# A change to a kernel

A Trainium2 kernel in raw Bass. Each change is traced through the code before it is run; then its result is given, and at the end why.

## The inputs

The reference program's inputs, by name, type and shape:

~~~text
L0_attn_x: float32 [8, 1024, 256]
L0_attn_Wq: float32 [16, 256, 64]
L0_attn_Wk: float32 [16, 256, 64]
L0_attn_Wv: float32 [16, 256, 64]
L0_attn_Wp: float32 [1024, 256]
L0_attn_bp: float32 [256]
L0_attn_rel_table: float32 [33, 16]
L0_ffn_W_r: float32 [256, 256]
L0_ffn_W_k: float32 [256, 256]
L0_ffn_W_v: float32 [256, 256]
L0_ffn_mu_r: float32 [256]
L0_ffn_mu_k: float32 [256]
~~~

## The kernel

This version passes the check below. Parts that the changes do not touch are left out, as marked.

~~~python
from contextlib import ExitStack
from math import log
import concourse.bass as bass
from concourse import mybir
P = 128
B, T, C, H, D = 8, 1024, 256, 16, 64
NBUCKET, MAX_REL = 33, 16
KT = C // P
NB = T // P
NPAIR = H // 2
# ... lines 11 to 17 stand in the diff
MASKED = -3.0e38
EPS = 1e-5
# ... lines 20 to 22 left out
VW = 2 * (D + 1) + 2 * D
# ... lines 24 to 27 left out
ALU = mybir.AluOpType
ACT = mybir.ActivationFunctionType
# ... lines 30 to 51 stand in the diff
         [(5, 256, 512, 0, True)], [(6, 384, 512, 0, True)], [(7, 0, 512, 0, False)], [(7, 512, 512, 0, True)]]
NF = len(FILLS)
NT = len(TILES)
# ... lines 55 to 58 left out
class Span:
    def __init__(self, lo, hi):
        self.lo, self.hi = lo, hi
        self.has = {}
# ... lines 63 to 65 left out
    def before(self, name):
        found = set()
        for n in range(self.lo, self.hi):
            at, back, hit = NAMES.index(name) - 1, 0, None
            while n - back >= -LEAD and hit is None:
# ... lines 71 to 74 left out
                else:
                    at -= 1
            found.add(hit)
        assert len(found) == 1
# ... lines 79 to 89 stand in the diff
    with ExitStack() as ctx:
# ... lines 91 to 94 left out
        def sem(name):
            return ctx.enter_context(nc.semaphore(name))
        o_dram = nc.dram_tensor("o_scratch", [B * T, H * D], F32, kind="Internal").ap()
        band_dram = nc.dram_tensor("band_scratch", [2, H, P * ROW], F32, kind="Internal").ap()
        ident = sb("ident", [P, P], F32)
# ... lines 100 to 134 left out
        row_max = [sb(f"row_max{c}", [P, P], F32) for c in range(2)]
# ... lines 136 to 139 left out
        probs_f32 = sb("probs_f32", [P, 2, 1024], F32)
# ... lines 141 to 150 left out
        x2 = [sb(f"x2_{k}", [P, C], F32) for k in range(2)]
# ... lines 152 to 155 left out
        k_act = sb("k_act", [P, KT, P], F32)
# ... lines 157 to 159 left out
        max_ps = ps("max_ps", [P, 2, 512])
        misc = [ps(f"misc{k}", [P, 512]) for k in range(2)]
        weights_in, small_in = sem("weights_in"), sem("small_in")
        table_in, band_out, band_in = sem("table_in"), sem("band_out"), sem("band_in")
        pool_setup, top_ready, top_reduced = sem("pool_setup"), sem("top_ready"), sem("top_reduced")
        vec_setup, split_hi, split_lo = sem("vec_setup"), sem("split_hi"), sem("split_lo")
# ... lines 166 to 172 stand in the diff
        v_in = [sem(f"v_in{k}") for k in range(2)]
        shift_ready = [sem(f"shift_ready{c}") for c in range(2)]
        shift_in = [[sem(f"shift_in{c}_{k}") for k in range(2)] for c in range(2)]
        filled, fill_used = sem("filled"), sem("fill_used")
        max_ready = sem("max_ready")
        scored, score_biased, exp_done = sem("scored"), sem("score_biased"), sem("exp_done")
        hi_done, lo_done_dve, lo_done_pool = sem("hi_done"), sem("lo_done_dve"), sem("lo_done_pool")
# ... lines 180 to 182 left out
        o_cur_in, x_res_in, oT_ready = sem("o_cur_in"), sem("x_res_in"), sem("oT_ready")
        y_ready, x2_ready, x2T_ready = sem("y_ready"), sem("x2_ready"), sem("x2T_ready")
        carried, delta_ready, mixed_ready = sem("carried"), sem("delta_ready"), sem("mixed_ready")
        gate_ready, relu_ready = sem("gate_ready"), sem("relu_ready")
        k_act_ready, z_ready = sem("k_act_ready"), sem("z_ready")
        out_ready, out_stored = sem("out_ready"), sem("out_stored")
        ln_bufs, ln_sems = {}, {}
# ... lines 190 to 195 left out
        def wait(eng, semaphore, value):
            if isinstance(value, int) and value <= 0:
                return
            eng.wait_ge(semaphore, value)
        def plain(eng):
            eng.nop(nofuse=True)
        def freed(name, n):
# ... lines 203 to 205 left out
            if name[0] in "qk":
                return proj_lo, 4 * k - 3 + ("q0", "q1", "k0", "k1").index(name) if name != "rk" else k
            if name in ("v0", "v1"):
# ... lines 209 to 216 stand in the diff
            else:
# ... lines 218 to 251 left out
        def _(sp):
# ... lines 253 to 271 left out
            def load_shift(m, par, ahead, c):
                side, _ = parity(m, par, ahead)
                held(shift_ready[c], 2 * m + par + ahead + 1)
                for h in range(2):
                    sp.dma_start(q_low[side][D:D + 1, h, c * 512:(c + 1) * 512],
                                 shift_row[c][4 * h:4 * h + 4, :]).then_inc(shift_in[c][side], 16)
            def load_values(m, par):
                n = 2 * m + par
                side, _ = parity(m, par, 1)
                held(v_ready, 4 * (m + par + 1))
                held(full["o3"], n)
                sp.dma_start(v_pair[side][:], v_calc[:, :, side, :]).then_inc(v_in[side], 16)
            def store_chunk(m, par, back, c):
# ... lines 285 to 287 left out
                if not isinstance(m, int):
                    pair, batch = sp.snap(pair), sp.snap(batch)
                for k in range(2 * c, 2 * c + 2):
                    held(o_ready[k], n + 1)
# ... lines 292 to 298 stand in the diff
                sp.dma_start(o_cur[:], o_rows[g]).then_inc(o_cur_in, 16)
            def load_residual(g):
                held(x2_ready, g)
                sp.dma_start(x_res[:], x_rows[g]).then_inc(x_res_in, 16)
# ... lines 303 to 305 left out
            def store_out(g):
                held(out_ready, g + 1)
                sp.dma_start(out_rows[g], out_sb[:]).then_inc(out_stored, 16)
# ... lines 309 to 326 left out
            for span in ALL_SPANS:
                def body(m, par, has=span.has):
                    n = 2 * m + par
                    if has["xt"]:
                        load_head(n + HEAD_LEAD)
                    if has["att"]:
                        load_shift(m, par, 0, 1)
                    if has["prev"]:
# ... lines 335 to 354 stand in the diff
        def _(pe):
            def opened(name, n, span):
                before = span.before(name)
                semaphore, value = (xt_lo, NB - 1 + BANK[name]) if before is None else freed(before[0], n - before[1])
                pe.wait_ge(semaphore, value)
                return misc[BANK[name]]
# ... lines 361 to 398 left out
            def score(m, par, ahead, t):
                n = 2 * m + par + ahead
                side, count = parity(m, par, ahead)
                c, j, col, width = TILES[t]
                if t == 0:
# ... lines 404 to 413 stand in the diff
                    pe.matmul(tile[:, h, 0:width], k_both[side][:, h, j * P:(j + 1) * P],
# ... lines 415 to 418 left out
            def fill(m, par, f, heads):
                n = 2 * m + par + 1
                side, _ = parity(m, par, 1)
# ... lines 422 to 427 stand in the diff
                    for h in range(2):
# ... lines 429 to 431 left out
                for i, key, width, col, diagonal in FILLS[f]:
                    if diagonal:
                        window = min(width, WIN)
                        for h in range(2):
                            last = pe.matmul(max_ps[:, h, col + width - window:col + width], ident_bf[:],
# ... lines 437 to 457 stand in the diff
                    for h in range(2):
                        at = (2 * e + h) * (D + 1)
                        for j in range(i + 1):
# ... lines 461 to 468 left out
                            last = pe.matmul(bank[:, at:at + D + 1], low, v_high, start=False, stop=j == i)
                last.then_inc(full[name], 1)
# ... lines 471 to 477 stand in the diff
                    last = pe.transpose(bank[:, j * P:(j + 1) * P], o_cur[:, c * P:(c + 1) * P], ident[:])
                last.then_inc(full[name], 1)
            def tail_project(n, span):
                pe.wait_ge(oT_ready, 2 * (n - PROJ_LAG + 1))
                bank = opened("proj", n, span)
                for c in range(H * D // P):
# ... lines 484 to 496 stand in the diff
                for i in range(KT):
                    for k in range(KT):
# ... lines 499 to 501 left out
            def tail_value(n, span):
                pe.wait_ge(k_act_ready, n - FFN_LAG + 1)
                bank = opened("ffn", n, span)
                for k in range(KT):
                    last = pe.matmul(bank[:, 0:C], k_act[:, k, :], wv_sb[:, k, :], start=k == 0, stop=k == KT - 1)
                last.then_inc(full["ffn"], 1)
# ... lines 508 to 512 left out
            for span in ALL_SPANS:
                def body(m, par, span=span, has=span.has):
                    n = 2 * m + par
                    late = m + 1
                    pairs, ring = late % 4 * 2 * P, late // 4 % 2 * T
                    if has["qkv"] and not isinstance(m, int):
                        pairs, ring = pe.snap(pairs), pe.snap(ring)
                    pair = pairs + par * P
# ... lines 521 to 603 stand in the diff
            def high_part(name, m, par):
                n = 2 * m + par
                side, count = parity(m, par, LEAD)
                act.wait_ge(full[name], finished(name, n))
                if name == "q0":
                    wait(act, spread_in[side], 16 * 12 * (count - 1))
                half = int(name[1])
                nc.scalar.copy(qk_hi["qk".index(name[0])][side][:, half * 512:(half + 1) * 512],
                               misc[BANK[name]][:]).then_inc(proj_hi, 1)
# ... lines 613 to 616 left out
            def values_high(name, m, par):
# ... lines 618 to 620 left out
                if name == "v0" and par == 0:
                    for side in range(2):
                        wait(act, v_in[side], 16 * (m + 1))
                dst = v_calc[:, first:first + 2, :, 0:2 * (D + 1)].rearrange("p i a (h d) -> p (i a) h d", h=2)
                nc.scalar.copy(dst[:, :, :, 0:D], misc[BANK[name]][:].rearrange("p (i h d) -> p i h d", h=2, d=D)
                               ).then_inc(v_hi, 1)
# ... lines 627 to 633 stand in the diff
                                     scale=-1.0 / SHIFT_UNIT).then_inc(shift_ready[c], 1)
            def exponential(m, par, ahead, t):
                n = 2 * m + par + ahead
                c, j, col, width = TILES[t]
                if t in TILE_BIAS:
                    act.wait_ge(score_biased, NBIAS * n + biased_before(t))
# ... lines 640 to 647 stand in the diff
                                     scale=score_unit[:]).then_inc(exp_done, 1)
            def high_probs(m, par, ahead, t):
# ... lines 650 to 652 left out
                if t == 0:
                    wait(act, full["o1"], n)
                if t == 4:
                    wait(act, full["o3"], n)
# ... lines 657 to 663 stand in the diff
            def tail_outputs(name, n):
# ... lines 665 to 687 stand in the diff
            for span in ALL_SPANS:
# ... lines 689 to 697 stand in the diff
                        high_probs(m, par, 0, 3)
                    if has["qkv"]:
                        high_part("q0", m, par)
                    if has["att"]:
# ... lines 702 to 755 stand in the diff
            def statistics(name, src, k, loaded, value):
                bn, mv = ln_bufs[name][:2]
                stats, aggr, _, normed = ln_sems[name]
# ... lines 759 to 790 left out
            def low_probs(m, par, ahead, t):
                n = 2 * m + par + ahead
                c, j, col, width = TILES[t]
                at = PT1[j] if c else PT0[j]
                high, low = ((probs1 if c else probs0)[:, a, at:at + 2 * width].rearrange("p (h t) -> p h t", h=2)
                             for a in range(2))
                dve.wait_ge(hi_done, NT * n + t + 1)
                dve.tensor_tensor(low, score_ps[t % 2][:, :, 0:width], high, ALU.subtract).then_inc(lo_done_dve, 1)
# ... lines 799 to 808 left out
            def join_maxima(m, par, ahead):
                n = 2 * m + par + ahead
                dve.wait_ge(fill_used, NF * (n + 1))
                both = row_max[1][:, 0:8].rearrange("p (h i) -> p h i", h=2)
                dve.tensor_tensor(both, both, row_max_a[:], ALU.max).then_inc(max_ready, 1)
            def add_bias(m, par, ahead, t, heads):
                n = 2 * m + par + ahead
                first, start, width = TILE_BIAS[t]
                dve.wait_ge(scored, NT * n + t + 1)
                at = score_ps[t % 2][:, :, first:first + width]
                dve.tensor_tensor(at, at, bandT[:, bass.ds(heads, 2), start:start + width],
                                  ALU.add).then_inc(score_biased, 1)
            def outputs(k, m, par, back):
# ... lines 822 to 828 left out
                dve.tensor_tensor(o_stage[:, 2 * k:2 * k + 2].rearrange("p i h d -> p (i h) d"), src[:, :, 0:D],
                                  inv_sum[k][:].rearrange("p (a o) -> p a o", o=1).to_broadcast([P, 4, D]),
                                  ALU.mult).then_inc(o_ready[k], 1)
            def projected(n):
                g = n - PROJ_LAG
                dve.wait_ge(full["proj"], g + 1)
# ... lines 835 to 841 stand in the diff
                    for k in range(KT):
                        dve.scalar_tensor_tensor(mixed[:, i, k, :], delta[:, k, :], mu_sb[:, i, k:k + 1],
                                                 x2T[:, k, 0:P], ALU.mult, ALU.add).then_inc(mixed_ready, 1)
# ... lines 845 to 849 left out
                dve.scalar_tensor_tensor(z[:], gate[:], 1.0, misc[BANK["ffn"]][:, 0:C], ALU.add,
                                         ALU.mult).then_inc(z_ready, 1)
# ... lines 852 to 945 left out
            for span in ALL_SPANS:
                def body(m, par, has=span.has):
                    n = 2 * m + par
                    heads = m % 4 * 4 + par * 2
# ... lines 950 to 1027 stand in the diff
                        head_low(n + HEAD_LEAD, slot, misc[BANK["xt"]])
# ... lines 1029 to 1036 stand in the diff
        def _(pool):
            def low_probs(m, par, ahead, t):
                n = 2 * m + par + ahead
                c, j, col, width = TILES[t]
# ... lines 1041 to 1075 stand in the diff
                pool.wait_ge(ln_sems["z"][3], g + 1)
                pool.tensor_tensor(out_sb[:], x2[par][:], out_sb[:], ALU.add).then_inc(out_ready, 1)
            pool.memset(ident[:], 0.0).then_inc(pool_setup, 1)
# ... lines 1079 to 1089 left out
            pool.wait_ge(top_ready, 1)
            pool.partition_all_reduce(top_all[:], top[:], P, bass.bass_isa.ReduceOp.max).then_inc(top_reduced, 1)
# ... lines 1092 to 1120 stand in the diff
    import concourse.bacc as bacc
# ... lines 1122 to 1144 left out
~~~

## The check

Each version is built for the chip and then run in the instruction-level simulator with its race detector on. The run must end, and the outputs must be finite and agree with the reference within bounds. A version can fail by a data race, a semaphore race, a deadlock, NaN or inf, wrong values, a read of memory that it has not written, or a refusal by the build. The simulator fills memory that was never written with NaN and refuses most reads of bytes that still belong to an earlier tile.

## Change 1, to the kernel above

~~~diff
--- before.py
+++ after.py
@@ -11,7 +11,7 @@
 N = B * NPAIR
 G = B * NB
 LEAD, HEAD_LEAD = 2, NB + 2
-OT_LAG, PROJ_LAG, FFN_LAG = NPAIR, NPAIR + 1, NPAIR + 2
+PROJ_LAG, MIX_LAG, FFN_LAG = NPAIR, NPAIR + 1, NPAIR + 2
 RING = 2 * T
 WIN = P + MAX_REL
 ROW = WIN + P
@@ -30,22 +30,22 @@
 AX = mybir.AxisListType
 F32, F16, BF16, I32 = mybir.dt.float32, mybir.dt.float16, mybir.dt.bfloat16, mybir.dt.int32
 RANGES = {"att": (0, N), "prev": (1, N + 1), "next": (-1, N - 1), "qkv": (-LEAD, N - LEAD),
-          "xt": (-LEAD, G - HEAD_LEAD), "ot": (OT_LAG, G + OT_LAG), "proj": (PROJ_LAG, G + PROJ_LAG),
+          "xt": (-LEAD, G - HEAD_LEAD), "proj": (PROJ_LAG, G + PROJ_LAG), "mix": (MIX_LAG, G + MIX_LAG),
           "ffn": (FFN_LAG, G + FFN_LAG)}
-TASKS = [("o2", 0, "prev"), ("proj", 1, "proj"), ("o3", 0, "prev"), ("q0", 1, "qkv"), ("o0", 0, "att"),
-         ("ffn", 1, "ffn"), ("q1", 0, "qkv"), ("o1", 1, "att"), ("k0", 1, "qkv"), ("mt0", 0, "next"),
-         ("k1", 0, "qkv"), ("x2t", 1, "proj"), ("v0", 0, "qkv"), ("ot0", 1, "ot"), ("v1", 0, "qkv"),
-         ("xt", 1, "xt"), ("ot1", 0, "ot"), ("rk", 1, "proj")]
+TASKS = [("o2", 0, "prev"), ("v0", 1, "qkv"), ("o3", 0, "prev"), ("q0", 1, "qkv"), ("ffn", 0, "ffn"),
+         ("o0", 1, "att"), ("q1", 0, "qkv"), ("k0", 1, "qkv"), ("o1", 0, "att"), ("ot0", 1, "proj"),
+         ("k1", 0, "qkv"), ("x2t", 1, "mix"), ("v1", 1, "qkv"), ("ot1", 0, "proj"), ("proj", 0, "proj"),
+         ("xt", 1, "xt"), ("rk", 0, "mix")]
 BANK = {name: bank for name, bank, _ in TASKS}
 PART = {name: part for name, _, part in TASKS}
 NAMES = [name for name, _, _ in TASKS]
-SPANS = ([(n, n + 1) for n in range(-2, 2)] + [(2, 8), (8, 9), (9, 10), (10, 54), (54, 62)]
+SPANS = ([(n, n + 1) for n in range(-2, 2)] + [(2, 8), (8, 9), (9, 10), (10, 54), (54, 55), (55, 56), (56, 62)]
          + [(n, n + 1) for n in range(62, G + FFN_LAG)])
 TILES = ([(0, j, P * j, 512 - P * j) for j in range(4)]
          + [(1, j, max(0, P * j - 512), 512 - max(0, P * j - 512)) for j in range(8)])
 PT0 = [0, 1024, 1792, 2304]
 PT1 = [0, 1024, 2048, 3072, 4096, 5120, 5888, 6400]
-POOL_TILES = (0, 2, 4, 6, 8, 10)
+POOL_TILES = (4, 6, 7, 8, 10)
 TILE_BIAS = {**{t: (0, 0, WIN) for t in (0, 1, 2, 8, 9, 10)}, 3: (0, 0, P), 11: (0, 0, P), 7: (0, P, MAX_REL)}
 FILLS = [[(0, 0, 128, 0, True), (6, 0, 384, 128, False)], [(1, 0, 256, 0, True), (5, 0, 256, 256, False)],
          [(2, 0, 384, 0, True), (4, 0, 128, 384, False)], [(3, 0, 512, 0, True)], [(4, 128, 512, 0, True)],
@@ -79,11 +79,13 @@
         return found.pop()
 ALL_SPANS = [Span(lo, hi) for lo, hi in SPANS]
 def finished(name, n):
-    return n + {"o2": 0, "o3": 0, "o0": 1, "o1": 1, "mt0": 2, "mt1": 1, "xt": HEAD_LEAD + 1, "ot0": 1 - OT_LAG,
-                "ot1": 1 - OT_LAG, "ffn": 1 - FFN_LAG, "proj": 1 - PROJ_LAG, "x2t": 1 - PROJ_LAG,
-                "rk": 1 - PROJ_LAG}.get(name, LEAD + 1)
+    return n + {"o2": 0, "o3": 0, "o0": 1, "o1": 1, "mt0": 2, "mt1": 2, "xt": HEAD_LEAD + 1, "ot0": 1 - PROJ_LAG,
+                "ot1": 1 - PROJ_LAG, "proj": 1 - PROJ_LAG, "x2t": 1 - MIX_LAG, "rk": 1 - MIX_LAG,
+                "ffn": 1 - FFN_LAG}.get(name, LEAD + 1)
 def biased_before(t):
     return sum(1 for k in TILE_BIAS if k <= t)
+def lows_before(t, pool):
+    return sum(1 for k in range(t + 1) if (k in POOL_TILES) == pool)
 def parity(m, par, ahead):
     return (par + ahead) % 2, m + (par + ahead) // 2 + 1
 def build(nc, x, wqkv, wp, bp, table, w_r, w_k, w_v, mu_r, mu_k, out):
@@ -166,7 +168,7 @@
         ident_ready, ones_ready = sem("ident_ready"), sem("ones_ready")
         x0_in, x0_stats, x0_aggr, x0_root, x0_ready = (
             sem("x0_in"), sem("x0_stats"), sem("x0_aggr"), sem("x0_root"), sem("x0_ready"))
-        full = {name: sem(f"full_{name}") for name in NAMES + ["mt1"]}
+        full = {name: sem(f"full_{name}") for name in NAMES + ["mt0", "mt1"]}
         xh_in, xh_ready, xt_hi, xt_lo = sem("xh_in"), sem("xh_ready"), sem("xt_hi"), sem("xt_lo")
         proj_hi, proj_lo, v_hi, v_ready = sem("proj_hi"), sem("proj_lo"), sem("v_hi"), sem("v_ready")
         spread_in = [sem(f"spread_in{k}") for k in range(2)]
@@ -209,8 +211,10 @@
                 return v_ready, 2 * k - 1 + int(name[1])
             if name in ("ot0", "ot1"):
                 return oT_ready, 2 * k - 1 + int(name[2])
-            return {"proj": y_ready, "ffn": z_ready, "mt0": shift_ready[0], "x2t": x2T_ready, "xt": xt_lo,
+            return {"proj": y_ready, "ffn": z_ready, "x2t": x2T_ready, "xt": xt_lo,
                     "rk": relu_ready}[name], k
+        def copy_of(par, t):
+            return probs_f32[:, (par * lows_before(NT - 1, True) + lows_before(t, True) - 1) % 2]
         def rolled(eng, span, body):
             if span.hi - span.lo == 1:
                 body(span.lo // 2, span.lo % 2)
@@ -292,7 +296,7 @@
                 sp.dma_start(o_pairs[batch, pair][:, 4 * c:4 * c + 4, :],
                              o_stage[:, 4 * c:4 * c + 4].rearrange("p i h d -> p i (h d)")).then_inc(o_stored[c], 16)
             def load_outputs(n):
-                g = n - OT_LAG
+                g = n - PROJ_LAG
                 for c in range(2):
                     held(o_stored[c], 16 * n if not isinstance(n, int) or n < N else 16 * N)
                 held(full["ot1"], g)
@@ -335,20 +339,19 @@
                         store_chunk(m, par, 1, 1)
                     if has["next"] and par == 0:
                         load_values(m, par)
-                    if has["ot"]:
+                    if has["proj"]:
                         load_outputs(n)
+                        load_residual(n - PROJ_LAG)
+                    if has["next"]:
+                        load_shift(m, par, 1, 0)
                     if has["att"]:
                         store_chunk(m, par, 0, 0)
-                    if has["ot"]:
-                        load_residual(n - OT_LAG)
-                    if has["next"]:
-                        load_shift(m, par, 1, 0)
+                    if has["ffn"]:
+                        store_out(n - FFN_LAG)
                     if has["qkv"]:
                         spread_pair(m, par)
                     if has["next"] and par == 1:
                         load_values(m, par)
-                    if has["ffn"]:
-                        store_out(n - FFN_LAG)
                 rolled(sp, span, body)
             held(out_stored, 16 * G)
         @block.tensor
@@ -404,10 +407,12 @@
                     pe.wait_ge(spread_in[side], 16 * 12 * count)
                 if t in (0, 4):
                     pe.wait_ge(shift_in[c][side], 32 * count)
-                if t % 2:
-                    wait(pe, lo_done_dve, NT // 2 * n + t // 2)
+                if (t - 2) % NT in POOL_TILES:
+                    wait(pe, exp_done, NT * n + t - 1)
                 else:
-                    wait(pe, exp_done, NT * n + t - 1)
+                    per_pair = lows_before(NT - 1, False)
+                    wait(pe, lo_done_dve, per_pair * n + lows_before(t - 2, False) if t > 1 else
+                         per_pair * (n - 1) + lows_before(NT + t - 2, False))
                 tile = score_ps[t % 2]
                 cols = slice(512 * c + col, 512 * (c + 1))
                 for h in range(2):
@@ -422,6 +427,8 @@
                 if f == 0:
                     pe.wait_ge(proj_hi, 4 * (n + 1))
                     wait(pe, shift_ready[1], n)
+                elif f == 4:
+                    pe.wait_ge(shift_ready[0], n + 1)
                 else:
                     pe.wait_ge(fill_used, NF * n + f)
                 for i, key, width, col, diagonal in FILLS[f][::-1]:
@@ -437,21 +444,20 @@
                                              band_bf[:, bass.ds(heads + h, 1), WIN - window:WIN].rearrange(
                                                  "p o j -> p (o j)"), start=False, stop=True)
                 last.then_inc(filled, 1)
-            def transpose_maxima(c, n, span):
+            def transpose_maxima(c, n):
                 if c == 0:
                     pe.wait_ge(fill_used, NF * (n + 1) + 4)
-                    pe.transpose(opened("mt0", n, span)[:, 0:P], row_max[0][:], ident[:]).then_inc(full["mt0"], 1)
                 else:
-                    pe.wait_ge(max_ready, n + 1)
-                    pe.transpose(max_ps[:, 0, 0:P], row_max[1][:], ident[:]).then_inc(full["mt1"], 1)
+                    pe.wait_ge(max_ready, n + 2)
+                pe.transpose(max_ps[:, 0, 0:P], row_max[c][:], ident[:]).then_inc(full[f"mt{c}"], 1)
             def weigh_values(k, m, par, back, span):
                 n = 2 * m + par - back
                 name = f"o{k}"
                 side, count = parity(m, par, -back)
                 if k == 0:
                     pe.wait_ge(v_in[side], 16 * count)
-                pe.wait_ge(lo_done_dve, NT // 2 * n + (1, 2, 5, 6)[k])
-                pe.wait_ge(lo_done_pool, NT // 2 * n + (1, 2, 5, 6)[k])
+                for lows, pool in ((lo_done_dve, False), (lo_done_pool, True)):
+                    wait(pe, lows, lows_before(NT - 1, pool) * n + lows_before((1, 3, 9, 11)[k], pool))
                 bank = opened(name, n + back, span)
                 for e in range(2):
                     i = 2 * k + e
@@ -471,7 +477,7 @@
             def tail_transpose(name, n, span):
                 half = int(name[2])
                 if half == 0:
-                    pe.wait_ge(o_cur_in, 16 * (n - OT_LAG + 1))
+                    pe.wait_ge(o_cur_in, 16 * (n - PROJ_LAG + 1))
                 bank = opened(name, n, span)
                 for j in range(4):
                     c = half * 4 + j
@@ -484,13 +490,13 @@
                     last = pe.matmul(bank[:, 0:C], oT[:, c, :], wp_sb[:, c, :], start=c == 0, stop=c == H * D // P - 1)
                 last.then_inc(full["proj"], 1)
             def tail_residual_transpose(n, span):
-                pe.wait_ge(ln_sems["x2"][3], n - PROJ_LAG + 1)
+                pe.wait_ge(ln_sems["x2"][3], n - MIX_LAG + 1)
                 bank = opened("x2t", n, span)
                 for k in range(KT):
                     last = pe.transpose(bank[:, k * P:(k + 1) * P], y[:, k * P:(k + 1) * P], ident[:])
                 last.then_inc(full["x2t"], 1)
             def tail_gate_and_key(n, span):
-                pe.wait_ge(mixed_ready, 2 * KT * (n - PROJ_LAG + 1))
+                pe.wait_ge(mixed_ready, 2 * KT * (n - MIX_LAG + 1))
                 bank = opened("rk", n, span)
                 for k in range(KT):
                     pe.matmul(bank[:, 0:C], mixed[:, 0, k, :], wr_sb[:, k, :], start=k == 0, stop=k == KT - 1)
@@ -521,83 +527,85 @@
                     heads = (m + par) % 4 * 4 + (2 - 2 * par)
                     if has["next"] and not isinstance(m, int):
                         heads = pe.snap(heads)
+                    if has["next"]:
+                        fill(m, par, 0, heads)
+                    if has["att"]:
+                        score(m, par, 0, 1)
                     if has["prev"]:
                         weigh_values(2, m, par, 1, span)
-                    if has["att"]:
-                        transpose_maxima(1, n, span)
-                        score(m, par, 0, 1)
+                    if has["qkv"]:
+                        project_v("v0", n, 4 * par, pairs, ring, span)
+                    if has["next"]:
+                        fill(m, par, 1, heads)
+                    if has["att"]:
+                        score(m, par, 0, 2)
+                    if has["prev"]:
+                        weigh_values(3, m, par, 1, span)
+                    if has["next"]:
+                        fill(m, par, 2, heads)
+                    if has["att"]:
+                        score(m, par, 0, 3)
+                    if has["qkv"]:
+                        project_qk("q0", n, pair, ring, span)
+                    if has["next"]:
+                        fill(m, par, 3, heads)
+                    if has["att"]:
+                        score(m, par, 0, 4)
+                    if has["ffn"]:
+                        tail_value(n, span)
+                    if has["att"]:
+                        weigh_values(0, m, par, 0, span)
+                        score(m, par, 0, 5)
+                    if has["next"]:
+                        transpose_maxima(0, n)
+                    if has["qkv"]:
+                        project_qk("q1", n, pair, ring, span)
+                    if has["next"]:
+                        fill(m, par, 4, heads)
+                    if has["att"]:
+                        score(m, par, 0, 6)
+                    if has["qkv"]:
+                        project_qk("k0", n, pair, ring, span)
+                    if has["next"]:
+                        fill(m, par, 5, heads)
+                    if has["att"]:
+                        weigh_values(1, m, par, 0, span)
+                        score(m, par, 0, 7)
+                    if has["proj"]:
+                        tail_transpose("ot0", n, span)
+                    if has["qkv"]:
+                        project_qk("k1", n, pair, ring, span)
+                    if has["next"]:
+                        fill(m, par, 6, heads)
+                    if has["mix"]:
+                        tail_residual_transpose(n, span)
+                    if has["att"]:
+                        score(m, par, 0, 8)
+                    if has["qkv"]:
+                        project_v("v1", n, 4 * par + 2, pairs, ring, span)
+                    if has["proj"]:
+                        tail_transpose("ot1", n, span)
+                    if has["next"]:
+                        fill(m, par, 7, heads)
+                    if has["att"]:
+                        score(m, par, 0, 9)
                     if has["proj"]:
                         if span.lo == PROJ_LAG:
                             pe.wait_ge(vec_setup, TAIL_READY)
                         tail_project(n, span)
-                    if has["att"]:
-                        score(m, par, 0, 2)
-                    if has["prev"]:
-                        weigh_values(3, m, par, 1, span)
-                    if has["att"]:
-                        score(m, par, 0, 3)
-                    if has["qkv"]:
-                        project_qk("q0", n, pair, ring, span)
-                    if has["next"]:
-                        fill(m, par, 0, heads)
-                    if has["att"]:
-                        score(m, par, 0, 4)
-                        weigh_values(0, m, par, 0, span)
-                    if has["next"]:
-                        fill(m, par, 1, heads)
-                    if has["att"]:
-                        score(m, par, 0, 5)
-                    if has["ffn"]:
-                        tail_value(n, span)
-                    if has["qkv"]:
-                        project_qk("q1", n, pair, ring, span)
-                    if has["next"]:
-                        fill(m, par, 2, heads)
-                    if has["att"]:
-                        score(m, par, 0, 6)
-                        weigh_values(1, m, par, 0, span)
-                    if has["next"]:
-                        fill(m, par, 3, heads)
-                    if has["att"]:
-                        score(m, par, 0, 7)
-                    if has["qkv"]:
-                        project_qk("k0", n, pair, ring, span)
-                    if has["next"]:
-                        transpose_maxima(0, n, span)
-                        fill(m, par, 4, heads)
-                    if has["att"]:
-                        score(m, par, 0, 8)
-                    if has["qkv"]:
-                        project_qk("k1", n, pair, ring, span)
-                    if has["next"]:
-                        fill(m, par, 5, heads)
-                    if has["proj"]:
-                        tail_residual_transpose(n, span)
-                    if has["att"]:
-                        score(m, par, 0, 9)
-                    if has["next"]:
-                        fill(m, par, 6, heads)
+                    if has["next"]:
+                        fill(m, par, 8, heads)
                     if has["att"]:
                         score(m, par, 0, 10)
-                    if has["qkv"]:
-                        project_v("v0", n, 4 * par, pairs, ring, span)
-                    if has["ot"]:
-                        tail_transpose("ot0", n, span)
-                    if has["next"]:
-                        fill(m, par, 7, heads)
-                    if has["att"]:
-                        score(m, par, 0, 11)
-                    if has["qkv"]:
-                        project_v("v1", n, 4 * par + 2, pairs, ring, span)
                     if has["xt"]:
                         head_transpose(n, span)
-                    if has["next"]:
-                        fill(m, par, 8, heads)
+                    if has["att"]:
+                        score(m, par, 0, 11)
+                    if has["mix"]:
+                        tail_gate_and_key(n, span)
+                    if has["next"]:
+                        transpose_maxima(1, n)
                         score(m, par, 1, 0)
-                    if has["ot"]:
-                        tail_transpose("ot1", n, span)
-                    if has["proj"]:
-                        tail_gate_and_key(n, span)
                 rolled(pe, span, body)
         @block.scalar
         def _(act):
@@ -627,7 +635,7 @@
             def shift(m, par, ahead, c):
                 n = 2 * m + par + ahead
                 side, count = parity(m, par, ahead - 1)
-                src = max_ps[0:8, 0, 0:P] if c else misc[BANK["mt0"]][0:8, 0:P]
+                src = max_ps[0:8, 0, 0:P]
                 act.wait_ge(full[f"mt{c}"], n + 1)
                 wait(act, shift_in[c][side], 32 * count)
                 nc.scalar.activation(shift_row[c][:], src, ACT.Identity, bias=shift_bias[0:8, :],
@@ -640,8 +648,9 @@
                 else:
                     act.wait_ge(scored, NT * n + t + 1)
                 if t in POOL_TILES:
-                    wait(act, lo_done_pool, NT // 2 * n + t // 2 - 1)
-                    dst = probs_f32[:, t // 2 % 2, 0:2 * width].rearrange("p (h t) -> p h t", h=2)
+                    at = lows_before(NT - 1, True) * n + lows_before(t, True) - 1
+                    wait(act, lo_done_pool, at - 1)
+                    dst = copy_of(par + ahead, t)[:, 0:2 * width].rearrange("p (h t) -> p h t", h=2)
                 else:
                     dst = score_ps[t % 2][:, :, 0:width]
                 nc.scalar.activation(dst, score_ps[t % 2][:, :, 0:width], ACT.Exp,
@@ -657,7 +666,7 @@
                 at = PT1[j] if c else PT0[j]
                 dst = (probs1 if c else probs0)[:, 0, at:at + 2 * width].rearrange("p (h t) -> p h t", h=2)
                 if t in POOL_TILES:
-                    src = probs_f32[:, t // 2 % 2, 0:2 * width].rearrange("p (h t) -> p h t", h=2)
+                    src = copy_of(par + ahead, t)[:, 0:2 * width].rearrange("p (h t) -> p h t", h=2)
                 else:
                     src = score_ps[t % 2][:, :, 0:width]
                 nc.scalar.copy(dst, src).then_inc(hi_done, 1)
@@ -665,23 +674,25 @@
                 half = int(name[2])
                 act.wait_ge(full[name], finished(name, n))
                 if half == 0:
-                    wait(act, full["proj"], n - OT_LAG)
+                    wait(act, full["proj"], n - PROJ_LAG)
                 nc.scalar.copy(oT[:, half * 4:half * 4 + 4, :],
                                misc[BANK[name]][:].rearrange("p (c t) -> p c t", c=4)).then_inc(oT_ready, 1)
             def tail_tokens(n):
-                g = n - PROJ_LAG
+                g = n - MIX_LAG
                 act.wait_ge(full["x2t"], g + 1)
                 act.wait_ge(carried, KT * (g + 1))
                 nc.scalar.copy(x2T[:, :, 1:P + 1],
                                misc[BANK["x2t"]][:, 0:C].rearrange("p (k t) -> p k t", k=KT)).then_inc(x2T_ready, 1)
             def tail_gate(n):
-                g = n - PROJ_LAG
+                g = n - MIX_LAG
                 act.wait_ge(full["rk"], g + 1)
                 wait(act, z_ready, g)
                 nc.scalar.activation(gate[:], misc[BANK["rk"]][:, 0:C], ACT.Tanh, scale=0.5).then_inc(gate_ready, 1)
                 wait(act, full["ffn"], g)
                 nc.scalar.activation(k_act[:], misc[BANK["rk"]][:, C:2 * C].rearrange("p (k t) -> p k t", k=KT),
                                      ACT.Relu).then_inc(relu_ready, 1)
+                act.wait_ge(relu_ready, g + 1)
+                nc.scalar.activation(k_act[:], k_act[:], ACT.Square).then_inc(k_act_ready, 1)
             for g in range(NB):
                 head_high(g, g * P, misc[g % 2])
             act.wait_ge(vec_setup, SCALES_READY)
@@ -689,9 +700,11 @@
                 def body(m, par, has=span.has):
                     n = 2 * m + par
                     if has["att"]:
-                        shift(m, par, 0, 1)
                         exponential(m, par, 0, 1)
                         high_probs(m, par, 0, 1)
+                    if has["qkv"]:
+                        values_high("v0", m, par)
+                    if has["att"]:
                         exponential(m, par, 0, 2)
                         high_probs(m, par, 0, 2)
                         exponential(m, par, 0, 3)
@@ -702,54 +715,54 @@
                         exponential(m, par, 0, 4)
                         high_probs(m, par, 0, 4)
                         exponential(m, par, 0, 5)
+                    if has["next"]:
+                        shift(m, par, 1, 0)
+                    if has["att"]:
                         high_probs(m, par, 0, 5)
                     if has["qkv"]:
                         high_part("q1", m, par)
                     if has["att"]:
                         exponential(m, par, 0, 6)
                         high_probs(m, par, 0, 6)
+                    if has["qkv"]:
+                        high_part("k0", m, par)
+                    if has["att"]:
                         exponential(m, par, 0, 7)
-                    if has["qkv"]:
-                        high_part("k0", m, par)
-                    if has["next"]:
-                        shift(m, par, 1, 0)
+                    if has["proj"]:
+                        tail_outputs("ot0", n)
                     if has["att"]:
                         high_probs(m, par, 0, 7)
+                    if has["mix"]:
+                        tail_tokens(n)
                     if has["qkv"]:
                         high_part("k1", m, par)
                     if has["att"]:
                         exponential(m, par, 0, 8)
                     if has["proj"]:
-                        tail_tokens(n)
+                        tail_outputs("ot1", n)
                     if has["att"]:
                         high_probs(m, par, 0, 8)
+                    if has["qkv"]:
+                        values_high("v1", m, par)
+                    if has["att"]:
                         exponential(m, par, 0, 9)
                         high_probs(m, par, 0, 9)
                         exponential(m, par, 0, 10)
-                    if has["qkv"]:
-                        values_high("v0", m, par)
-                    if has["att"]:
-                        high_probs(m, par, 0, 10)
-                    if has["ot"]:
-                        tail_outputs("ot0", n)
-                    if has["att"]:
-                        exponential(m, par, 0, 11)
-                    if has["qkv"]:
-                        values_high("v1", m, par)
-                    if has["att"]:
-                        high_probs(m, par, 0, 11)
                     if has["xt"]:
                         slot = (m + HEAD_LEAD // 2) % (RING // P // 2) * 2 * P
                         slot = (slot if isinstance(m, int) else act.snap(slot)) + par * P
                         head_high(n + HEAD_LEAD, slot, misc[BANK["xt"]])
+                    if has["att"]:
+                        high_probs(m, par, 0, 10)
+                        exponential(m, par, 0, 11)
+                        high_probs(m, par, 0, 11)
+                    if has["next"]:
+                        shift(m, par, 1, 1)
+                    if has["mix"]:
+                        tail_gate(n)
                     if has["next"]:
                         exponential(m, par, 1, 0)
-                    if has["ot"]:
-                        tail_outputs("ot1", n)
-                    if has["next"]:
                         high_probs(m, par, 1, 0)
-                    if has["proj"]:
-                        tail_gate(n)
                 rolled(act, span, body)
         @block.vector
         def _(dve):
@@ -835,7 +848,7 @@
                 wait(dve, full["x2t"], g)
                 dve.tensor_tensor(y[:], misc[BANK["proj"]][:, 0:C], bp_sb[:], ALU.add).then_inc(y_ready, 1)
             def mix(n):
-                g = n - PROJ_LAG
+                g = n - MIX_LAG
                 dve.wait_ge(delta_ready, g + 1)
                 wait(dve, full["rk"], g)
                 for i in range(2):
@@ -950,78 +963,84 @@
                     next_heads = (m + par) % 4 * 4 + (2 - 2 * par)
                     if not isinstance(m, int):
                         heads, next_heads = dve.snap(heads), dve.snap(next_heads)
-                    if has["prev"]:
-                        outputs(2, m, par, 1)
+                    if has["next"]:
+                        maxima(m, par, 1, 0)
                     if has["att"]:
                         add_bias(m, par, 0, 1, heads)
                     if has["xt"]:
                         statistics("xh", xh, n + LEAD, xh_in, 16 * (n + LEAD + 1))
-                    if has["att"]:
+                    if has["prev"]:
+                        outputs(2, m, par, 1)
+                    if has["att"]:
+                        low_probs(m, par, 0, 0)
                         low_probs(m, par, 0, 1)
-                    if has["proj"]:
-                        projected(n)
-                    if has["att"]:
                         add_bias(m, par, 0, 2, heads)
-                    if has["proj"]:
-                        statistics("y", y, n - PROJ_LAG, y_ready, n - PROJ_LAG + 1)
+                    if has["next"]:
+                        maxima(m, par, 1, 1)
+                    if has["qkv"]:
+                        values_low("v0", m, par)
+                    if has["mix"]:
+                        statistics("x2", x2[(par + 1) % 2], n - MIX_LAG, x2_ready, n - MIX_LAG + 1)
+                    if has["next"]:
+                        maxima(m, par, 1, 2)
+                    if has["att"]:
+                        add_bias(m, par, 0, 3, heads)
                     if has["prev"]:
                         outputs(3, m, par, 1)
                     if has["att"]:
-                        add_bias(m, par, 0, 3, heads)
+                        low_probs(m, par, 0, 2)
+                    if has["qkv"]:
+                        low_part("q0", m, par)
+                    if has["next"]:
+                        maxima(m, par, 1, 3)
+                    if has["att"]:
                         low_probs(m, par, 0, 3)
-                    if has["qkv"]:
-                        low_part("q0", m, par)
-                    if has["next"]:
-                        maxima(m, par, 1, 0)
-                    if has["att"]:
-                        outputs(0, m, par, 0)
-                    if has["next"]:
-                        maxima(m, par, 1, 1)
                     if has["ffn"]:
                         gated(n)
                         statistics("z", z, n - FFN_LAG, z_ready, n - FFN_LAG + 1)
                     if has["att"]:
+                        outputs(0, m, par, 0)
+                    if has["next"]:
+                        maxima(m, par, 1, 4)
+                    if has["qkv"]:
+                        low_part("q1", m, par)
+                    if has["att"]:
                         low_probs(m, par, 0, 5)
-                    if has["qkv"]:
-                        low_part("q1", m, par)
-                    if has["next"]:
-                        maxima(m, par, 1, 2)
+                    if has["next"]:
+                        maxima(m, par, 1, 5)
+                    if has["qkv"]:
+                        low_part("k0", m, par)
+                    if has["att"]:
+                        outputs(1, m, par, 0)
+                        add_bias(m, par, 0, 7, heads)
+                    if has["next"]:
+                        maxima(m, par, 1, 6)
+                    if has["att"]:
+                        add_bias(m, par, 0, 8, heads)
+                    if has["qkv"]:
+                        low_part("k1", m, par)
+                    if has["next"]:
+                        maxima(m, par, 1, 7)
+                    if has["att"]:
+                        add_bias(m, par, 0, 9, heads)
+                    if has["qkv"]:
+                        values_low("v1", m, par)
+                    if has["mix"]:
+                        mix(n)
+                    if has["att"]:
+                        low_probs(m, par, 0, 9)
                     if has["proj"]:
-                        statistics("x2", x2[(par + 1) % 2], n - PROJ_LAG, x2_ready, n - PROJ_LAG + 1)
-                    if has["att"]:
-                        outputs(1, m, par, 0)
-                    if has["next"]:
-                        maxima(m, par, 1, 3)
-                    if has["att"]:
-                        add_bias(m, par, 0, 7, heads)
-                    if has["qkv"]:
-                        low_part("k0", m, par)
-                    if has["next"]:
-                        maxima(m, par, 1, 4)
-                    if has["att"]:
-                        add_bias(m, par, 0, 8, heads)
-                        low_probs(m, par, 0, 7)
-                    if has["qkv"]:
-                        low_part("k1", m, par)
-                    if has["next"]:
-                        maxima(m, par, 1, 5)
-                    if has["att"]:
-                        add_bias(m, par, 0, 9, heads)
-                    if has["next"]:
-                        maxima(m, par, 1, 6)
+                        projected(n)
+                    if has["next"]:
+                        maxima(m, par, 1, 8)
                     if has["att"]:
                         add_bias(m, par, 0, 10, heads)
-                        low_probs(m, par, 0, 9)
-                    if has["qkv"]:
-                        values_low("v0", m, par)
+                    if has["next"]:
+                        join_maxima(m, par, 1)
+                    if has["att"]:
+                        add_bias(m, par, 0, 11, heads)
                     if has["proj"]:
-                        mix(n)
-                    if has["next"]:
-                        maxima(m, par, 1, 7)
-                    if has["att"]:
-                        add_bias(m, par, 0, 11, heads)
-                    if has["qkv"]:
-                        values_low("v1", m, par)
+                        statistics("y", y, n - PROJ_LAG, y_ready, n - PROJ_LAG + 1)
                     if has["xt"]:
                         slot = (m + HEAD_LEAD // 2) % (RING // P // 2) * 2 * P
                         slot = (slot if isinstance(m, int) else dve.snap(slot)) + par * P
@@ -1029,8 +1048,6 @@
                     if has["att"]:
                         low_probs(m, par, 0, 11)
                     if has["next"]:
-                        maxima(m, par, 1, 8)
-                        join_maxima(m, par, 1)
                         add_bias(m, par, 1, 0, next_heads)
                 rolled(dve, span, body)
         @block.gpsimd
@@ -1041,35 +1058,31 @@
                 at = PT1[j] if c else PT0[j]
                 high, low = ((probs1 if c else probs0)[:, a, at:at + 2 * width] for a in range(2))
                 pool.wait_ge(hi_done, NT * n + t + 1)
-                pool.tensor_tensor(low, probs_f32[:, t // 2 % 2, 0:2 * width], high,
+                pool.tensor_tensor(low, copy_of(par + ahead, t)[:, 0:2 * width], high,
                                    ALU.subtract).then_inc(lo_done_pool, 1)
             def head(n):
                 k = n + LEAD
                 normalise(pool, "xh", xh[:], xh[:], k, (full["xt"], 0))
             def residual(n, par):
                 g = n - PROJ_LAG
-                dst = x2[(par + 1) % 2]
+                dst = x2[par]
                 normalise(pool, "y", dst[:], y[:], g, (out_ready, g - 1))
                 pool.wait_ge(ln_sems["y"][3], g + 1)
                 pool.wait_ge(x_res_in, 16 * (g + 1))
                 pool.tensor_tensor(dst[:], x_res[:], dst[:], ALU.add).then_inc(x2_ready, 1)
             def residual_norm(n, par):
-                g = n - PROJ_LAG
+                g = n - MIX_LAG
                 normalise(pool, "x2", y[:], x2[(par + 1) % 2][:], g, (x2_ready, 0))
                 wait(pool, mixed_ready, 2 * KT * g)
                 for k in range(KT):
                     pool.tensor_tensor(x2T[:, k, 0:1], x2T[:, k, P:P + 1], keep_carry[:, bass.ds(g, 1)],
                                        ALU.mult).then_inc(carried, 1)
             def difference(n):
-                g = n - PROJ_LAG
+                g = n - MIX_LAG
                 pool.wait_ge(x2T_ready, g + 1)
                 pool.wait_ge(carried, KT * (g + 1))
                 wait(pool, mixed_ready, 2 * KT * g)
                 pool.tensor_tensor(delta[:], x2T[:, :, 1:P + 1], x2T[:, :, 0:P], ALU.subtract).then_inc(delta_ready, 1)
-            def key_square(n):
-                g = n - FFN_LAG
-                pool.wait_ge(relu_ready, g + 1)
-                pool.tensor_tensor(k_act[:], k_act[:], k_act[:], ALU.mult).then_inc(k_act_ready, 1)
             def final(n, par):
                 g = n - FFN_LAG
                 normalise(pool, "z", out_sb[:], z[:], g, (out_stored, 16 * g))
@@ -1092,29 +1105,24 @@
             for span in ALL_SPANS:
                 def body(m, par, has=span.has):
                     n = 2 * m + par
-                    if has["att"]:
-                        low_probs(m, par, 0, 0)
-                    if has["ffn"]:
-                        key_square(n)
                     if has["xt"]:
                         head(n)
-                    if has["att"]:
-                        low_probs(m, par, 0, 2)
+                    if has["mix"]:
+                        residual_norm(n, par)
+                    if has["att"]:
+                        low_probs(m, par, 0, 4)
+                    if has["ffn"]:
+                        final(n, par)
+                    if has["att"]:
+                        low_probs(m, par, 0, 6)
+                        low_probs(m, par, 0, 7)
+                    if has["mix"]:
+                        difference(n)
+                    if has["att"]:
+                        low_probs(m, par, 0, 8)
+                        low_probs(m, par, 0, 10)
                     if has["proj"]:
                         residual(n, par)
-                    if has["att"]:
-                        low_probs(m, par, 0, 4)
-                    if has["proj"]:
-                        residual_norm(n, par)
-                    if has["att"]:
-                        low_probs(m, par, 0, 6)
-                    if has["proj"]:
-                        difference(n)
-                    if has["att"]:
-                        low_probs(m, par, 0, 8)
-                        low_probs(m, par, 0, 10)
-                    if has["ffn"]:
-                        final(n, par)
                 rolled(pool, span, body)
 def kernel(**inputs):
     import numpy as np
~~~

### Trace

1. The diff, hunk by hunk.
   - Lags and ranges: `ot` folds into `proj` (lag 8), `mix` is new (lag 9), `ffn` is lag 10.
   - `TASKS`: new order and banks over `misc[0]` and `misc[1]`. `mt0` leaves the list, and `v0` moves from 13th to 2nd.
   - `SPANS` is split at 54, 55 and 56. `POOL_TILES` becomes (4, 6, 7, 8, 10).
   - `finished`, `lows_before`, `full`, `freed` and `copy_of`: new counts, and the slot of `probs_f32`.
   - SP: `load_outputs` and `load_residual` join, and `store_out` moves up.
   - PE: the waits of `score`, `fill` and `weigh_values`; both maxima transposes now use `max_ps` bank 0; new issue order.
   - ACT: `shift` source, `copy_of`, lags, a Square on `k_act`, new order with `values_high("v0")` early.
   - DVE: new order. Pool: `x2` parity, lags, `key_square` removed, new order.

2. `TASKS` against PE order. PE issues o2, v0, o3, q0, ffn, o0, q1, k0, o1, ot0, k1, x2t, v1, ot1, proj, xt, rk. That is the order of the list, so `before` finds the true previous occupant of each bank.

3. Do the score banks free correctly? The non-pool tiles are 0, 1, 2, 3, 5, 9, 11, seven per pair.
   - `score` t=0 follows tile 10, a pool tile: `exp_done` 12n-1, and tile 10 of pair n-1 is the (12n-1)th. Good.
   - t=1 follows tile 11: 7(n-1)+7 = 7n. Good.
   - t=2 follows tile 0: 7n+1. t=6 follows tile 4: exp 12n+5. Both are right.
   - DVE issues its lows in the order 0, 1, 2, 3, 5, 9, 11, so the counts mean what they say.

4. `probs_f32` slots. The global index of a copy is 5n+i, and `copy_of` takes (5·par+i)%2, equal because 10m is even. `exponential` waits for `lo_done_pool` at-1, which covers index at-2, the last user of the slot. It closes for tiles 4, 6, 7, 8 and 10. Width 512 gives 1024 columns, which fits.

5. `max_ps` shared by mt0 and mt1.
   - mt0 waits for `fill_used` 9(n+1)+4, so fills 0 to 3 are read.
   - Fill 4 waits for `shift_ready[0]` at pair+1, so ACT has read the transpose.
   - mt1 waits for `max_ready` n+2, and the join waits for all nine fills.
   - The next fill 0 waits for `shift_ready[1]` at the pair number. The Trainium skill's PSUM page says that TensorE, VectorE and ScalarE on one bank and quadrant at once is a collision; these waits separate them.

6. `shift_row`. `shift(m, par, 1, c)` waits for `shift_in[c]` of pair n at 32(m+1), two DMAs of 16 per pair. At n=-1 the count is 0 and is skipped. It holds.

7. `x2` parity. `residual` in body n writes `x2[par]`. In body n+1 `residual_norm` and the statistics read `x2[(par+1)%2]`, the same buffer. In body n+2 `final` reads `x2[par]`, before that body's `residual` on Pool, with `out_ready` g-1 also waited. For `y`, `projected` waits for `full["x2t"]` g, and x2t of token g-1 comes earlier in the same PE body. The new Square waits for `relu_ready` g+1 first.

8. `v0` moved early: who releases `v_calc`? In `values_high`, for `v0` with par 0, ACT executes `wait(act, v_in[side], 16 * (m + 1))` for both sides. `load_values` uses side (par+1)%2, so side 1 is loaded only in par 0 bodies.
   - n=-2: the value is 0 and is skipped.
   - n=0: `v_in[1]` must reach 16, from the load in body 0. `has["prev"]` starts at 1, so no store stands before that load, and `v_ready` 4 comes from bodies -2 and -1. It passes.
   - n=2 (m=1): `v_in[1]` must reach 32. Body 0 gave 16, and the other 16 come only from `load_values(1, 0)` in body 2.

9. What precedes that load on SP in body 2? The printed order is `load_head`, `load_shift(m, par, 0, 1)`, `store_chunk(m, par, 1, 1)`, then `load_values` for par 0.
   - `load_values` itself holds `full["o3"]` at 2. PE issues v0, fill 1, score 2, then o3. These need maxima 0, low 0 and the drain of o2, all early on DVE, so o3 is reached.
   - `store_chunk` with c=1 runs `for k in range(2 * c, 2 * c + 2): held(o_ready[k], n + 1)`, so it holds `o_ready[2]` and `o_ready[3]` for the previous pair, pair 1. The line that sets its `n` is left out, but the DMA reads `o_stage[:, 4:8]`, which `outputs(2)` and `outputs(3)` fill.

10. When does DVE raise `o_ready[3]` for pair 1? In body 2, at `outputs(3, m, par, 1)`. The new DVE order is maxima 0, `add_bias` 1, xh statistics, `outputs(2)`, low 0, low 1, `add_bias` 2, maxima 1, `values_low("v0")`, x2 statistics when present, maxima 2, `add_bias` 3, then `outputs(3)`. So `values_low("v0")` stands before it.
    - `values_low` is left out. It forms the low part of `v0` against the high part that ACT writes into `v_calc`, and the printed increment of `values_high` is `v_hi`. It has to wait for that increment.

11. Is there a way round? ACT stops at `values_high("v0")` after `high_probs` 1, waiting for `v_in[1]` 32. SP waits for `o_ready[3]` in `store_chunk`, with `load_values` queued behind it. DVE waits for `v_hi` in `values_low`, with `outputs(3)` queued behind it. Each queue is in program order, so the ring is ACT on SP, SP on DVE, DVE on ACT. In the old order `v0` came after `outputs(3)` on both engines, so the same store and load had already run. The ring depends on no timing: body 2 is the first par 0 body with `prev`, and it must be met there.

12. Remaining places. `load_residual` ahead of `load_shift(1, 0)` waits for `x2_ready` of body n-1 only. `store_out` ahead of `spread_pair` waits for `final` of the same body, while that spread is first needed a body later. Neither adds a cycle.

13. Weighing. The slot counts, banks and parities close. The early `v0` does not: its ACT wait needs a load queued behind a store that needs `outputs(3)`, which DVE issues after the low part of that same `v0`. The one unseen link is the `v_hi` wait in `values_low`, which the data requires. The forecast is a deadlock in body 2, before any output is written.

Verdict before the run: it deadlocks (chance of passing: 6 in 100).

### Result

The version deadlocked.

~~~text
DeadlockException: Deadlock detected!
simulate(): machine quiescent with 8 timeline(s) still parked — deadlock:
  Core 0: SP waits for DVE, DVE waits for ACT, ACT waits for SP.
  The program has branches, so an instruction said to be still to come may never run.
  Core 0: SP is stuck at I-213 (EventSemaphore, just before kernel.py:296): o_ready3 (Sem171) is 1 and must be >= 2. DVE I-11376 (TensorTensor, kernel.py:842) would add 1, but comes 8 instructions after I-11362, where DVE is stuck; 12 more instructions would add to it.
  Core 0: DVE is stuck at I-11362 (TensorTensor, kernel.py:802): v_hi (Sem143) is 8 and must be >= 9. ACT I-9286 (TensorCopy, kernel.py:633) would add 1, but ACT is stuck at it; 19 more instructions would add to it.
  Core 0: ACT is stuck at I-9286 (TensorCopy, kernel.py:633): v_in1 (Sem148) is 16 and must be >= 32. SP I-231 (DMACopy, kernel.py:287) would add 16, but comes 6 instructions after I-213, where SP is stuck; 5 more instructions would add to it.
  Core 0: PE is stuck at I-16390 (FusedRegOps, just before kernel.py:385): v_ready (Sem144) is 8 and must be >= 9. DVE I-11362 (TensorTensor, kernel.py:802) would add 1, but DVE is stuck at it; 19 more instructions would add to it.
  Core 0: PL is stuck at I-13931 (TensorTensor, kernel.py:1061): hi_done (Sem161) is 26 and must be >= 29. ACT I-9276 (TensorCopy, kernel.py:672) adds 1 on each pass of its loop, and ACT is stuck in that loop at I-9286; 142 mor
~~~

## Trying a fix

Step 11 found this ring. ACT at kernel.py:633 holds v_in1 at 16 of 32; its missing load is SP I-231, behind I-213, where o_ready3 is 1 of 2; DVE I-11362 needs v_hi 9. Loading ahead of the store keeps the early v0.

~~~diff
--- before.py
+++ after.py
@@ -336,8 +336,8 @@
                     if has["att"]:
                         load_shift(m, par, 0, 1)
+                    if has["next"] and par == 0:
+                        load_values(m, par)
                     if has["prev"]:
                         store_chunk(m, par, 1, 1)
-                    if has["next"] and par == 0:
-                        load_values(m, par)
                     if has["proj"]:
                         load_outputs(n)
~~~

The load then waits only for v_ready from earlier bodies and for o3, which PE issues behind v0, fill 1 and score 2. These need maxima 0, low 0 and outputs(2), all before the low part of v0 on DVE. No wait is dropped, so the load stays ordered against v_calc and v_pair. The par 1 load serves a later body and closes no ring. The risk is a race or a count further on that the deadlock hid. Chance of passing: 77 in 100.

The patched version passed the check.

The run confirms the swap by itself: the early `v0` stays on all engines and the check passes, though the patched version was not run on a chip. No wait is added or dropped. The store now queues behind a load that holds `full["o3"]`, which `outputs(3)` needs anyway, so the swap adds no ring through that wait. "Waits only" covers the load's own waits; `load_head` and `load_shift` still stand ahead of it.

## Why change 1 failed

The rule is that each queue runs in order, so a wait cannot be met by an instruction queued behind another wait that depends on it. It comes from the code and the message. Before the change the load also stood behind the store; the late `v0` protected it. The Trainium skill's page on debugging hangs names an unsatisfiable set of semaphore waits as a usual cause of a hang, so a chip would likely hang too (not run).

The trace in hindsight. Steps 8 to 11 decided it, with the right body, semaphores and engines.

Two links rested on left-out lines: the `n` inside `store_chunk` (step 9) and the `v_hi` wait in `values_low` (step 10, "It has to wait for that increment"). The message confirms both. It also supports step 9's claim that o3 is reached: PE likely waits at q0, past o3, for a `v_ready` count that the low part of `v0` owes.

Step 11 errs in "`v0` came after `outputs(3)` on both engines": `outputs` runs on DVE alone; on ACT the old v0 followed `exponential(m, par, 0, 10)`. The conclusion is unaffected. Step 13 errs in "The one unseen link": by step 9 the line that sets `n` in `store_chunk` was unseen too. The pass of the patched version agrees with step 12, which found no further cycle.

To carry over. When a task is moved earlier on several in-order queues, take each wait it executes, find the instruction that satisfies it, and check that nothing queued ahead of that instruction needs work now queued behind the moved task.
